# A change to a kernel

A Trainium2 kernel in raw Bass. Each change is traced through the code before it is run; then its result is given, and at the end why.

## The inputs

The reference program's inputs, by name, type and shape:

~~~text
x: float32 [128, 64, 128]
ctx_1024: float32 [128, 64, 128]
mask_1xS2_if1: int32 [1, 64]
L0_xattn_ln1_g: float32 [128]
L0_xattn_ln1_b: float32 [128]
L0_xattn_w_qkv: float32 [384, 128]
L0_xattn_w_prj1: float32 [128, 128]
L0_xattn_b_prj1: float32 [128]
L0_xattn_ln2_g: float32 [128]
L0_xattn_ln2_b: float32 [128]
L0_xattn_w_q: float32 [128, 128]
L0_xattn_w_kv: float32 [256, 128]
L0_xattn_w_prj2: float32 [128, 128]
L0_xattn_b_prj2: float32 [128]
L0_xattn_ln3_g: float32 [128]
L0_xattn_ln3_b: float32 [128]
L0_xattn_w_fc1: float32 [512, 128]
L0_xattn_b_fc1: float32 [512]
L0_xattn_w_fc2: float32 [128, 512]
L0_xattn_b_fc2: float32 [128]
L1_xattn_norm_w: float32 [128]
L1_xattn_Wq: float32 [128, 128]
L1_xattn_Wkv: float32 [256, 128]
L1_xattn_Wo: float32 [128, 128]
L2_xattn_Wqkv: float32 [128, 384]
L2_xattn_Wo1: float32 [128, 128]
L2_xattn_bo1: float32 [128]
L2_xattn_g1: float32 [128]
L2_xattn_b1: float32 [128]
L2_xattn_Wq: float32 [128, 128]
L2_xattn_Wk: float32 [128, 128]
L2_xattn_Wv: float32 [128, 128]
L2_xattn_Wo2: float32 [128, 128]
L2_xattn_bo2: float32 [128]
L2_xattn_g2: float32 [128]
L2_xattn_b2: float32 [128]
L2_xattn_W1: float32 [128, 512]
L2_xattn_bf1: float32 [512]
L2_xattn_W2: float32 [512, 128]
L2_xattn_bf2: float32 [128]
L2_xattn_g3: float32 [128]
L2_xattn_b3: float32 [128]
L3_xattn_Wqkv: float32 [128, 384]
L3_xattn_bqkv: float32 [384]
L3_xattn_Wos: float32 [128, 128]
L3_xattn_bos: float32 [128]
L3_xattn_Wq: float32 [128, 128]
L3_xattn_bq: float32 [128]
L3_xattn_Wkv: float32 [128, 256]
L3_xattn_bkv: float32 [256]
L3_xattn_Woc: float32 [128, 128]
L3_xattn_boc: float32 [128]
L3_xattn_W1: float32 [128, 512]
L3_xattn_b1: float32 [512]
L3_xattn_W2: float32 [512, 128]
L3_xattn_b2: float32 [128]
~~~

## The kernel

This version passes the check below. Parts that the changes do not touch are left out, as marked.

~~~python
from contextlib import ExitStack
import numpy as np
import concourse.bass as bass
from concourse import mybir
F32 = mybir.dt.float32
BF16 = mybir.dt.bfloat16
I32 = mybir.dt.int32
ALU = mybir.AluOpType
ACT = mybir.ActivationFunctionType
AX_X = mybir.AxisListType.X
P = 128
SEQS, LEN, DIM = 128, 64, 128
HEADS, HD = 16, 8
HID = 512
PAIRS = SEQS * LEN // P
STREAMS = 16
ROUNDS = PAIRS // STREAMS
LAYERS = 7
PER_ROUND = LAYERS * STREAMS
UNITS = PER_ROUND * ROUNDS
QUADS, SLOTS = 4, 4
HALVES = 2
HCH = HID // P
RING = 4
LAG = 1
QKV, TURN_IN, STATS = 2, 3, 4
VALUES, OUT = 2, 3
MLP_TURN, UP, DOWN = 4, 5, 6
FIRST = 24
SCALE = float(HD) ** -0.5
MASKED = -1e30
MLP_H_STEP = 5
L0_SELF, L0_CROSS, L1_CROSS, L2_SELF, L2_CROSS, L3_SELF, L3_CROSS = range(LAYERS)
CROSS = {L0_CROSS, L1_CROSS, L2_CROSS, L3_CROSS}
PRE_NORM = {L0_SELF: 1e-5, L0_CROSS: 1e-5, L1_CROSS: 1e-6, L3_SELF: 1e-6, L3_CROSS: 1e-6}
POST_NORM = {L2_SELF: (0, 1e-5), L2_CROSS: (1, 1e-5)}
MLP = {L0_CROSS: 0, L2_CROSS: 1, L3_CROSS: 2}
MLP_PRE_NORM = {L0_CROSS: 1e-5, L3_CROSS: 1e-6}
MLP_POST_NORM = {L2_CROSS: (2, 1e-6)}
GELU = {L0_CROSS: ACT.Gelu, L2_CROSS: ACT.Gelu, L3_CROSS: ACT.Gelu_apprx_tanh}
MASK = {L0_SELF: 0, L2_SELF: 1, L2_CROSS: 2}
QK_BIAS = {L0_SELF: 12, L0_CROSS: 14, L3_SELF: 16, L3_CROSS: 18}
N_BIAS = 20
KV_ROW, KV_HOME = 2 * SLOTS * P, SLOTS - 1
Q_COLS, K_COLS, V_COLS = slice(0, P), slice(P, 2 * P), slice(2 * P, 3 * P)
CTX_TURN, H_TURN, ATTN_TURN, MLP_TURNED = range(4)
def stream_of(j):
    return j % STREAMS
def behind(j):
    return LAG * STREAMS * (j % 2)
def layer_of(j):
    return (j - behind(j)) % PER_ROUND // STREAMS
def round_of(j):
    return (j - behind(j)) // PER_ROUND
def in_program(n):
    return behind(n) <= n < UNITS + behind(n)
def exists(r, j):
    return not isinstance(r, int) or in_program(PER_ROUND * r + j)
def has_mlp(r, j):
    return exists(r, j) and layer_of(j) in MLP
def turns_of(n):
    return [part for part, there in ((H_TURN, in_program(n + TURN_IN)), (ATTN_TURN, in_program(n - VALUES)),
                                     (MLP_TURNED, in_program(n - MLP_TURN) and layer_of(n - MLP_TURN) in MLP))
            if there]
class Norm:
    def __init__(self, sb, name, eps, steps, root):
        self.stats = sb(f"{name}_stats", [P, RING, 6])
        self.mean_var = sb(f"{name}_mean_var", [P, RING, 2])
        self.mean_sq = sb(f"{name}_mean_sq", [P, RING])
        self.var_eps = sb(f"{name}_var_eps", [P, RING])
        self.rstd = sb(f"{name}_rstd", [P, RING])
        self.normed = sb(f"{name}_normed", [P, RING, DIM])
        self.eps, self.steps, self.root = eps, steps, root
class Signal:
    def __init__(self, sem, per_layer=1, ring=1):
        self.sem = sem
        self.per_layer = [per_layer.get(layer, 0) if isinstance(per_layer, dict) else per_layer
                          for layer in range(LAYERS)]
        self.ring = ring
        self.round = STREAMS // ring * sum(self.per_layer)
        self.table = {}
    def total(self, n):
        if n not in self.table:
            self.table[n] = sum(self.per_layer[layer_of(i)] for i in range(n % self.ring, n + 1, self.ring)
                                if in_program(i))
        return self.table[n]
    def at(self, r, j, m=None):
        short = 0 if m is None else m - self.per_layer[layer_of(j)]
        if isinstance(r, int):
            return self.total(PER_ROUND * r + j) + short
        return r * self.round + (self.total(j) + short)
class PhaseSignal:
    def __init__(self, sem, happens):
        self.sem, self.happens = sem, happens
        self.table = {}
    def total(self, n):
        if n not in self.table:
            self.table[n] = sum(self.happens(i) for i in range(-STATS, n + 1))
        return self.table[n]
    def at(self, r, j):
        if isinstance(r, int):
            return self.total(PER_ROUND * r + j)
        return r * PER_ROUND + self.total(j)
def build(nc, a, out):
    ctx = ExitStack()
    with ctx:
        def sb(name, shape, dt=F32):
            return ctx.enter_context(nc.sbuf_tensor(name, shape, dt))
        def sem(name):
            return ctx.enter_context(nc.semaphore(name))
        def signal(name, per_layer=1, ring=1):
            return Signal(sem(name), per_layer, ring)
        ident = sb("ident", [P, P])
        ident_bf = sb("ident_bf", [P, LEN], BF16)
        causal = sb("causal", [P, LEN])
        rope_cos = sb("rope_cos", [P, LEN])
        rope_sin = sb("rope_sin", [P, LEN])
        w_q = sb("w_q", [P, LAYERS, DIM])
        w_k = sb("w_k", [P, LAYERS, DIM])
        w_v = sb("w_v", [P, LAYERS, DIM])
        w_o = sb("w_o", [P, LAYERS, DIM])
# ... lines 122 to 124 left out
        w_2 = sb("w_2", [P, len(MLP), HCH, DIM])
# ... lines 126 to 133 left out
        mask_bias = sb("mask_bias", [P, 3, LEN], BF16)
# ... lines 135 to 151 left out
        x_bias = sb("x_bias", [P, STREAMS, DIM])
# ... lines 153 to 157 left out
        kv_dram = nc.dram_tensor("kv_dram", (RING, (P + 1) * KV_ROW), F32).ap()
        row_max = sb("row_max", [P, HEADS])
        shifted = sb("shifted", [P, 2, HALVES, 512])
        probs = sb("probs", [P, HALVES, 4, P])
        pv_sb = sb("pv_sb", [P, HALVES, P])
        recip = sb("recip", [P, HEADS])
        attn = sb("attn", [P, DIM])
        turned = sb("turned", [P, 4, P])
        gelu = sb("gelu", [P, HCH, P])
        minus_half = sb("minus_half", [P, 1])
        eps = {1e-5: sb("eps_5", [P, 1]), 1e-6: sb("eps_6", [P, 1])}
        rope_a = sb("rope_a", [P, 2, P])
        rope_b = sb("rope_b", [P, 2, P])
        def banks(name, n=1):
            return ctx.enter_context(nc.psum_tensor(name, [P, n, 512] if n > 1 else [P, 512], F32))
        ps_scores = banks("ps_scores", QUADS)
        ps_scores_t = banks("ps_scores_t")
        ps_out = banks("ps_out")
        ps_wide = banks("ps_wide")
        ps_turn = banks("ps_turn")
# ... lines 178 to 185 left out
        def turns_there(n):
            return 1 if turns_of(n) else 0
# ... lines 188 to 204 left out
        attn_ready = signal("attn_ready")
        residual_done = signal("residual_done")
        mlp_residual_done = signal("mlp_residual_done", with_mlp)
# ... lines 208 to 224 left out
        rope_v_ready = signal("rope_v_ready", {L1_CROSS: 1})
# ... lines 226 to 240 left out
        def k_windows(c):
            lead = KV_HOME * P
            rows = kv_dram[c, lead:lead + P * KV_ROW].rearrange("(m x) -> m x", x=SLOTS * KV_ROW)
            return rows[:, 0:SLOTS * (KV_ROW - P)].rearrange("m (s y) -> m s y", s=SLOTS)[:, :, 0:SLOTS * P]
        def kv_rows(c):
            return kv_dram[c, 0:P * KV_ROW].rearrange("(p n x) -> p n x", n=2 * SLOTS, x=P)
# ... lines 247 to 249 left out
        def of_round(dram, r, s):
            if isinstance(r, int):
                return dram[r, s]
            return dram[bass.ds(r, 1), s, :, :].rearrange("r p c -> (r p) c")
        BODY = range(FIRST, FIRST + PER_ROUND)
        LAST = range(FIRST, PER_ROUND + LAG * STREAMS + DOWN + 2)
        def rounds(eng, phase):
            for j in range(-STATS, FIRST):
                phase(0, j)
            with eng.Fori(0, ROUNDS - 1) as r:
                for j in BODY:
                    phase(r, j)
            for j in LAST:
                phase(ROUNDS - 1, j)
        def pre_source(j):
            return (x_in if layer_of(j) == L0_SELF else x)[:, stream_of(j), :]
        def turned_parts(r, j):
            if isinstance(r, int):
                return turns_of(PER_ROUND * r + j)
            return [H_TURN, ATTN_TURN] + ([MLP_TURNED] if layer_of(j - MLP_TURN) in MLP else [])
        def load_count(r, j):
            return r * 16 + 16 * (round_of(j) + 1)
        def first_round(r, j):
            return isinstance(r, int) and PER_ROUND * r + j < STREAMS + behind(j)
        def attention_x(layer):
            return post_x_ready if layer in POST_NORM else residual_done
        def last_x(layer):
            if layer in MLP:
                return mlp_post_x_ready if layer in MLP_POST_NORM else mlp_residual_done
            return attention_x(layer)
        def col(name, lo=0):
            return a[name][lo:lo + P].unsqueeze(1)
        def row(name):
            return a[name].unsqueeze(0).to_broadcast([P, DIM])
        def chunks(name, n):
            return a[name].rearrange("(n p) c -> p n c", p=P) if n > 1 else a[name]
# ... lines 286 to 298 left out
        N_FIRST = len(loads)
# ... lines 300 to 328 left out
        N_LOADS = len(loads)
        def load_constants(eng, which):
            for n in range(which, N_LOADS, 3):
                done = (first_in_pool if n < N_FIRST else consts_in_pool) if which == 2 else \
                       (first_in if n < N_FIRST else consts_in)
                eng.dma_start(*loads[n]).then_inc(done, 16)
        pool_first, pool_all = len(range(2, N_FIRST, 3)), len(range(2, N_LOADS, 3))
        def wait_first_loads(eng):
            eng.wait_ge(first_in, 16 * (N_FIRST - pool_first))
            eng.wait_ge(first_in_pool, 16 * pool_first)
        def wait_other_loads(eng):
            eng.wait_ge(consts_in, 16 * (N_LOADS - N_FIRST - (pool_all - pool_first)))
            eng.wait_ge(consts_in_pool, 16 * (pool_all - pool_first))
        def by_row(cols):
            return cols.rearrange("p (g d n) -> p g n d", n=SLOTS, d=HD)
        def by_head(cols):
            return cols.rearrange("p (g n d) -> p g n d", n=SLOTS, d=HD)
        def by_parity(cols):
            return cols.rearrange("p (e d h) -> p h e d", e=2, d=HD)
        def by_pair(cols):
            return cols.rearrange("p (h e d) -> p h e d", e=2, d=HD)
# ... lines 350 to 355 left out
        def setup_psum(n):
            bank = ps_scores[:, n // 4, :] if n < 4 * QUADS else ps_scores_t[:, :]
            return bank[:, (n % 4) * P:(n % 4 + 1) * P]
        N_MEM = 13
        STORED_0 = 1
        with nc.Block() as block:
            @block.sync
            def _(sp):
# ... lines 364 to 381 left out
                def load_next(r, j, n):
                    s = stream_of(j)
                    sp.wait_ge(x_bias_ready.sem, x_bias_ready.at(r, j))
                    sp.dma_start(x_in[:, s, :], of_round(x_dram, n, s)).then_inc(x_loaded[s], 16)
                    sp.wait_ge(turns_ready.sem, turns_ready.at(r, j - TURN_IN))
                    sp.dma_start(ctx_in[:, s, :], of_round(ctx_dram, n, s)).then_inc(ctx_loaded[s], 16)
                def store(r, j, n):
                    s = stream_of(j)
                    sp.wait_ge(mlp_residual_done.sem, mlp_residual_done.at(r, j))
                    sp.dma_start(of_round(out_dram, n, s), x[:, s, :]).then_inc(stored[s], 16)
                sp.wait_ge(zeroed, 1)
# ... lines 393 to 398 left out
                def phase(r, j, this, following):
                    if exists(r, j + QKV):
                        spread(r, j + QKV)
                    i = j - FIRST
                    if following is not None and i >= 0 and layer_of(i) == L0_SELF and in_program(i):
                        load_next(r, i, following)
                    i = j - DOWN - 1
                    if exists(r, i) and layer_of(i) == L3_CROSS:
                        store(r, i, this)
# ... lines 408 to 418 left out
            def _(pool):
                load_constants(pool, 2)
                pool.memset(zeros[:, :], 0.0).then_inc(zeroed, 1)
                pool.memset(b_o_rows[:, L1_CROSS, :], 0.0).then_inc(setup_mem, 1)
                pool.memset(biases[:, N_BIAS - len(QK_BIAS) * 2:], 0.0).then_inc(setup_mem, 1)
                pool.memset(bias_wide[:, :], 0.0).then_inc(setup_mem, 1)
# ... lines 425 to 430 left out
                def inverse_root(r, j, norm):
                    b = j % RING
                    var = norm.mean_sq[:, b:b + 1] if layer_of(j) == L1_CROSS else norm.mean_var[:, b, 1:2]
                    pool.wait_ge(norm.steps.sem, norm.steps.at(r, j))
                    pool.tensor_tensor(norm.var_eps[:, b:b + 1], var, eps[norm.eps[layer_of(j)]][:, :],
                                       ALU.add).then_inc(norm.root.sem, 1)
                    pool.wait_ge(norm.root.sem, norm.root.at(r, j, 1))
                    pool.tensor_tensor(norm.rstd[:, b:b + 1], norm.var_eps[:, b:b + 1], minus_half[:, :],
                                       ALU.pow).then_inc(norm.root.sem, 1)
                def normalised(r, j, norm, src, rms=False):
                    b = j % RING
                    if not rms:
                        pool.tensor_tensor(norm.normed[:, b, :], src, norm.mean_var[:, b, 0:1]
                                           .to_broadcast([P, DIM]), ALU.subtract).then_inc(norm.root.sem, 1)
                        src = norm.normed[:, b, :]
                    pool.wait_ge(norm.root.sem, norm.root.at(r, j, 2 if rms else 3))
                    return pool.tensor_tensor(norm.normed[:, b, :], src, norm.rstd[:, b:b + 1]
                                              .to_broadcast([P, DIM]), ALU.mult)
                def pre_norm_end(r, j):
                    layer = layer_of(j)
                    if layer in PRE_NORM:
                        inverse_root(r, j, pre_norm)
                        normalised(r, j, pre_norm, pre_source(j), rms=layer == L1_CROSS) \
                            .then_inc(h_ready.sem, 1)
                def mlp_norm_end(r, j):
                    if layer_of(j) in MLP_PRE_NORM:
                        inverse_root(r, j, mlp_norm)
                        normalised(r, j, mlp_norm, x[:, stream_of(j), :]) \
                            .then_inc(mlp_h_ready.sem, MLP_H_STEP)
                def post_norm_end(r, j, norm, g, ready):
                    s, b = stream_of(j), j % RING
                    inverse_root(r, j, norm)
                    normalised(r, j, norm, x[:, s, :]).then_inc(norm.root.sem, 1)
                    pool.wait_ge(norm.root.sem, norm.root.at(r, j, 4))
                    pool.tensor_tensor(norm.normed[:, b, :], norm.normed[:, b, :], post_g[:, g, :],
                                       ALU.mult).then_inc(norm.root.sem, 1)
                    pool.wait_ge(norm.root.sem, norm.root.at(r, j, 5))
                    pool.tensor_tensor(x[:, s, :], norm.normed[:, b, :], post_b[:, g, :],
                                       ALU.add).then_inc(ready.sem, 1)
                def attention_bias(r, j):
                    layer, s = layer_of(j), stream_of(j)
                    if layer == L0_SELF:
                        pool.wait_ge(x_loaded[s], load_count(r, j))
                        src = x_in
                        if not first_round(r, j):
                            pool.wait_ge(mlp_residual_done.sem, mlp_residual_done.at(r, j - STREAMS))
                    else:
                        before = last_x(layer_of(j - STREAMS))
# ... lines 479 to 482 left out
                def mlp_bias(r, j):
                    layer, s = layer_of(j), stream_of(j)
                    pool.wait_ge(attention_x(layer).sem, attention_x(layer).at(r, j))
                    pool.tensor_tensor(x_bias[:, s, :], x[:, s, :], b_2_rows[:, MLP[layer], :],
                                       ALU.add).then_inc(mlp_x_bias_ready.sem, 1)
                def phase(r, j):
                    out, down = j - OUT, j - DOWN
                    if exists(r, j + 1):
                        attention_bias(r, j + 1)
                    if exists(r, down) and layer_of(down) in MLP_POST_NORM:
                        post_norm_end(r, down, mlp_post_norm, MLP_POST_NORM[layer_of(down)][0], mlp_post_x_ready)
                    if exists(r, out) and layer_of(out) in POST_NORM:
                        post_norm_end(r, out, post_norm, POST_NORM[layer_of(out)][0], post_x_ready)
                    if has_mlp(r, out):
                        mlp_norm_end(r, out)
                        mlp_bias(r, out)
                    if exists(r, j + STATS):
                        pre_norm_end(r, j + STATS)
                rounds(pool, phase)
            @block.scalar
            def _(act):
# ... lines 504 to 507 left out
                def copy_turned(r, j):
                    act.wait_ge(turns_ready.sem, turns_ready.at(r, j))
                    if exists(r, j + TURN_IN) and layer_of(j + TURN_IN) == L0_SELF:
                        nc.scalar.copy(ctx_t[:, stream_of(j + TURN_IN), :], ps_turn[:, 0:P]).then_inc(ctx_turned, 1)
                    parts = turned_parts(r, j)
                    lo, hi = parts[0], parts[-1] + 1
                    nc.scalar.copy(turned[:, lo:hi, :], ps_turn[:, lo * P:hi * P]
                                   .rearrange("p (n t) -> p n t", t=P)).then_inc(turned_copied.sem, 1)
                def copy_rows(r, j):
                    act.wait_ge(qkv_ready.sem, qkv_ready.at(r, j))
                    nc.scalar.copy(qkv_rows[:, j % RING, :, :], ps_wide[:, 0:3 * P]
                                   .rearrange("p (n t) -> p n t", t=P)).then_inc(rows_ready.sem, 1)
                def copy_rope_v(r, j):
                    act.wait_ge(qkv_ready.sem, qkv_ready.at(r, j))
                    nc.scalar.copy(qkv_rows[:, j % RING, 2, :], ps_turn[:, 0:P]).then_inc(rope_v_ready.sem, 1)
                def copy_pv(r, j):
                    act.wait_ge(pv_ready.sem, pv_ready.at(r, j))
                    nc.scalar.copy(pv_sb[:, :, :], ps_out[:, 0:256].rearrange("p (u t) -> p u t", u=2)) \
                        .then_inc(pv_copied.sem, 1)
                def gelus(r, j):
                    act.wait_ge(hidden_ready.sem, hidden_ready.at(r, j))
                    nc.scalar.activation(gelu[:, :, :], ps_wide[:, :].rearrange("p (c t) -> p c t", c=HCH),
                                         GELU[layer_of(j)]).then_inc(gelu_ready.sem, 1)
                def exps(r, j, u):
                    act.wait_ge(scores_t_ready.sem, scores_t_ready.at(r, j, u + 1))
                    nc.scalar.activation(probs[:, u, :, :], ps_scores_t[:, :]
                                         .rearrange("p (h t) -> p h t", h=4), ACT.Exp,
                                         scale=SCALE).then_inc(probs_ready.sem, 1)
                def phase(r, j):
                    if exists(r, j - VALUES):
                        copy_pv(r, j - VALUES)
                    if exists(r, j - 1):
                        exps(r, j - 1, 0)
                    if exists(r, j + QKV):
                        if layer_of(j + QKV) == L1_CROSS:
                            copy_rope_v(r, j + QKV)
                        else:
                            copy_rows(r, j + QKV)
                    if exists(r, j - 1):
                        exps(r, j - 1, 1)
                    if has_mlp(r, j - UP):
                        gelus(r, j - UP)
                    if turned_parts(r, j):
                        copy_turned(r, j)
                rounds(act, phase)
            @block.tensor
            def _(pe):
                wait_first_loads(pe)
                for n in range(20):
                    ins = nc.tensor.transpose(setup_psum(n), raw[:, n, :], ident[:, :])
                ins.then_inc(setup_pe, 1)
                pe.wait_ge(setup_dve, SETUP_RAW_T)
                for i, (n, vec) in enumerate(((0, 1), (1, 1), (2, 1), (3, 3), (4, 5), (5, 5), (6, 5), (7, 5))):
                    ins = nc.tensor.matmul(ps_wide[:, i:i + 1], raw_t[:, n, :], vecs[:, vec:vec + 1],
                                           start=True, stop=True)
                ins.then_inc(setup_pe, 1)
                pe.wait_ge(setup_dve, SETUP_WIDE)
                for i, layer in enumerate((0, 5, 6)):
                    nc.tensor.matmul(ps_turn[:, i * P:(i + 1) * P], b_v_wide[:, i, :], w_o[:, layer, :],
                                     start=True, stop=True)
                ins = nc.tensor.matmul(ps_turn[:, 384:388], order[:, :], natural_b[:, :], start=True, stop=True)
                ins.then_inc(setup_pe, 1)
                pe.wait_ge(setup_dve, SETUP_BIAS)
                nc.tensor.transpose(ps_out[:, 0:P], bias_wide[:, :], ident[:, :]).then_inc(setup_pe, 1)
                pe.wait_ge(setup_dve, SETUP_DVE)
                pe.wait_ge(setup_mem, N_MEM)
                def scores(r, j):
# ... lines 575 to 581 left out
                        for b in range(2):
                            ins = nc.tensor.matmul(ps_scores[64 * b:64 * b + 64, g, 0:256],
                                                   qkv_rows[rows, c, 0, 64 * b:64 * b + 64],
                                                   k_slots[rows, c, :, 64 * b:64 * b + 64],
                                                   start=True, stop=layer not in MASK)
                    if layer in MASK:
                        for g in range(QUADS):
                            rows = slice(64 * (g // 2), 64 * (g // 2) + 64)
                            for b in range(2):
                                ins = nc.tensor.matmul(ps_scores[64 * b:64 * b + 64, g, 0:256],
                                                       ident_bf[rows, :],
                                                       mask_bias[rows, MASK[layer], :].unsqueeze(1)
                                                       .to_broadcast([64, SLOTS, LEN]),
                                                       start=False, stop=True)
                    ins.then_inc(scores_ready.sem, 1)
                def values(r, j):
                    c = j % RING
                    pe.wait_ge(v_landed[c].sem, v_landed[c].at(r, j))
                    pe.wait_ge(probs_ready.sem, probs_ready.at(r, j))
                    for u in range(HALVES):
                        for b in range(2):
                            for h in range(4):
                                ins = nc.tensor.matmul(ps_out[32 * h:32 * h + 32,
                                                              u * P + 64 * b:u * P + 64 * b + 64],
                                                       v_ones[:, c, b, :, 4 * u + h],
                                                       probs[:, u, h, 64 * b:64 * b + 64], start=True, stop=True)
                    ins.then_inc(pv_ready.sem, 1)
                def transposes(r, j, u):
                    pe.wait_ge(shifted_ready.sem, shifted_ready.at(r, j, u + 1))
                    if u:
                        pe.wait_ge(probs_ready.sem, probs_ready.at(r, j, 1))
                    for h in range(4):
                        ins = nc.tensor.transpose(ps_scores_t[:, h * P:(h + 1) * P],
                                                  shifted[:, j % 2, u, h * P:(h + 1) * P], ident[:, :])
                    ins.then_inc(scores_t_ready.sem, 1)
                def turned_free(r, j):
                    pe.wait_ge(turned_copied.sem, turned_copied.at(r, j - 1))
                def wide_read(r, j):
                    if exists(r, j):
                        if layer_of(j) == L1_CROSS:
                            pe.wait_ge(rope_steps.sem, rope_steps.at(r, j))
                        else:
                            pe.wait_ge(rows_ready.sem, rows_ready.at(r, j))
                def qkv(r, j):
                    layer = layer_of(j)
                    tokens = turned[:, H_TURN, :]
                    kv_tokens = ctx_t[:, stream_of(j), :] if layer in CROSS else tokens
                    if exists(r, j - 1) and layer_of(j - 1) == L1_CROSS:
                        pe.wait_ge(rope_steps.sem, rope_steps.at(r, j - 1))
                    biased = layer in QK_BIAS
                    if biased:
                        nc.tensor.matmul(ps_wide[:, 0:2 * P], bias_parts[:, :],
                                         bias_sel_bf[:, QK_BIAS[layer]:QK_BIAS[layer] + 2].unsqueeze(2)
                                         .to_broadcast([P, 2, P]), start=True, stop=False)
                    nc.tensor.matmul(ps_wide[:, Q_COLS], w_q[:, layer, :], tokens, start=not biased, stop=not biased)
                    nc.tensor.matmul(ps_wide[:, K_COLS], w_k[:, layer, :], kv_tokens, start=not biased, stop=True)
                    if layer == L1_CROSS:
                        nc.tensor.matmul(ps_wide[:, 256:384], w_q_rot[:, :], tokens, start=True, stop=True)
                        nc.tensor.matmul(ps_wide[:, 384:512], w_k_rot[:, :], kv_tokens, start=True, stop=True) \
                            .then_inc(rope_in_ready.sem, 1)
                    dst = ps_turn[:, 0:P] if layer == L1_CROSS else ps_wide[:, V_COLS]
                    nc.tensor.matmul(dst, kv_tokens, w_v[:, layer, :], start=True, stop=True).then_inc(qkv_ready.sem, 1)
                def turn_bank_free(r, j):
                    if exists(r, j + QKV) and layer_of(j + QKV) == L1_CROSS:
                        pe.wait_ge(rope_v_ready.sem, rope_v_ready.at(r, j + QKV))
                    if not turned_parts(r, j - 1):
                        pe.wait_ge(residual_done.sem, residual_done.at(r, j - 1 - OUT))
                        pe.wait_ge(mlp_residual_done.sem, mlp_residual_done.at(r, j - 1 - DOWN))
                def mlp_down(r, j):
                    pe.wait_ge(gelu_ready.sem, gelu_ready.at(r, j))
                    for c in range(HCH):
                        ins = nc.tensor.matmul(ps_turn[:, 256:384], gelu[:, c, :], w_2[:, MLP[layer_of(j)], c, :],
                                               start=c == 0, stop=c == HCH - 1)
                    ins.then_inc(mlp_y_ready.sem, 1)
                def project(r, j):
                    nc.tensor.matmul(ps_turn[:, P:2 * P], turned[:, ATTN_TURN, :], w_o[:, layer_of(j), :],
                                     start=True, stop=True).then_inc(y_ready.sem, 1)
                def pv_t(r, j):
                    pe.wait_ge(pv_copied.sem, pv_copied.at(r, j))
                    for u in range(HALVES):
                        ins = nc.tensor.transpose(ps_out[:, 256 + u * P:256 + (u + 1) * P], pv_sb[:, u, :],
                                                  ident[:, :])
                    ins.then_inc(pv_t_ready.sem, 1)
                def mlp_up(r, j):
                    m = MLP[layer_of(j)]
                    wide_read(r, j + UP + QKV)
                    nc.tensor.matmul(ps_wide[:, :], bias_parts[:, :], bias_sel_bf[:, m * HCH:(m + 1) * HCH]
                                     .unsqueeze(2).to_broadcast([P, HCH, P]), start=True, stop=False)
                    for c in range(HCH):
                        ins = nc.tensor.matmul(ps_wide[:, c * P:(c + 1) * P], w_1[:, m, c * P:(c + 1) * P],
                                               turned[:, MLP_TURNED, :], start=False,
                                               stop=c == HCH - 1)
                    ins.then_inc(hidden_ready.sem, 1)
                def turns(r, j):
                    pe.wait_ge(residual_done.sem, residual_done.at(r, j - OUT))
                    pe.wait_ge(mlp_residual_done.sem, mlp_residual_done.at(r, j - DOWN))
                    if has_mlp(r, j - MLP_TURN):
                        unit = j - MLP_TURN
                        layer = layer_of(unit)
                        if layer in MLP_PRE_NORM:
                            pe.wait_ge(mlp_h_ready.sem, mlp_h_ready.at(r, unit))
                            src = mlp_norm.normed[:, unit % RING, :]
                        else:
                            pe.wait_ge(attention_x(layer).sem, attention_x(layer).at(r, unit))
                            src = x[:, stream_of(unit), :]
                        ins = nc.tensor.transpose(ps_turn[:, 384:512], src, ident[:, :])
                    if exists(r, j + TURN_IN):
                        unit = j + TURN_IN
                        layer, s = layer_of(unit), stream_of(unit)
                        if layer in PRE_NORM:
                            pe.wait_ge(h_ready.sem, h_ready.at(r, unit))
                            src = pre_norm.normed[:, unit % RING, :]
                        else:
                            if layer_of(unit - STREAMS) in POST_NORM:
                                pe.wait_ge(post_x_ready.sem, post_x_ready.at(r, unit - STREAMS))
                            src = x[:, s, :]
                        if layer == L0_SELF:
                            pe.wait_ge(ctx_loaded[s], load_count(r, unit))
                            nc.tensor.transpose(ps_turn[:, 0:P], ctx_in[:, s, :], ident[:, :])
                        ins = nc.tensor.transpose(ps_turn[:, P:2 * P], src, ident[:, :])
                    if exists(r, j - VALUES):
                        pe.wait_ge(attn_ready.sem, attn_ready.at(r, j - VALUES))
                        ins = nc.tensor.transpose(ps_turn[:, 256:384], attn[:, :], ident[:, :])
                    ins.then_inc(turns_ready.sem, 1)
                def phase(r, j):
                    if exists(r, j):
                        scores(r, j)
                    if exists(r, j - VALUES):
                        values(r, j - VALUES)
                    if exists(r, j - 1):
                        transposes(r, j - 1, 0)
                    turned_free(r, j)
                    if exists(r, j + QKV):
                        qkv(r, j + QKV)
                    if exists(r, j - VALUES):
                        pv_t(r, j - VALUES)
                    turn_bank_free(r, j)
                    if has_mlp(r, j - DOWN):
                        mlp_down(r, j - DOWN)
                    if exists(r, j - OUT):
                        project(r, j - OUT)
                    if exists(r, j - 1):
                        transposes(r, j - 1, 1)
                    if has_mlp(r, j - UP):
                        mlp_up(r, j - UP)
                    if turned_parts(r, j):
                        turns(r, j)
                rounds(pe, phase)
            @block.vector
            def _(dve):
                v = nc.vector
                for rows, one, zero in ((slice(0, 64), 16, 24), (slice(64, 128), 24, 16)):
                    v.memset(v_ones[rows, :, :, one:one + HD, :], 1.0).then_inc(setup_mem, 1)
                    v.memset(v_ones[rows, :, :, zero:zero + HD, :], 0.0).then_inc(setup_mem, 1)
                    v.memset(v_ones[rows, :, :, 24 - one:32 - one, :], 0.0).then_inc(setup_mem, 1)
                wait_first_loads(dve)
                for s in range(STREAMS):
                    v.memset(x[:, s, 0:1], 0.0).then_inc(stored[s], STORED_0)
                done = [0]
                def step(ins):
                    done[0] += 1
                    ins.then_inc(setup_dve, 1)
                def settle():
                    dve.wait_ge(setup_dve, done[0])
                dve.wait_ge(setup_pe, 1)
                def like(dst, src):
                    if len(dst.shape) == 2:
                        return src
                    return by_pair(src) if dst.shape[2] == 2 else by_head(src)
# ... lines 751 to 773 left out
                    step(v.tensor_copy(dst[:, :, 1, :], src[:, :, 0, :]))
                for i in range(4):
                    step(v.tensor_copy(by_parity(w_v[:, 3 + i, :]), by_pair(natural[:, 8 + i, :])))
                for i in range(8):
                    w = w_k if i % 2 else w_q
                    step(v.tensor_copy(by_row(w[:, 3 + i // 2, :]), by_head(natural[:, i, :])))
                for half in range(2):
                    rows = slice(64 * half, 64 * half + 64)
                    step(v.tensor_copy(ident_bf[rows, :], ident[rows, 64 * half:64 * half + 64]))
                step(v.tensor_copy(bias_sel_bf[:, :], bias_sel[:, :]))
                step(v.tensor_copy(mask_f[:, :], mask_int[:, :]))
                settle()
                step(v.tensor_tensor(valid[:, :], causal[:, :], mask_f[:, :], ALU.mult))
                settle()
                for i, src in enumerate((causal, valid, mask_f)):
                    step(v.tensor_scalar(mask_bias[:, i, :], src[:, :], -1.0, -MASKED, ALU.add, ALU.mult))
                dve.wait_ge(setup_pe, 3)
                step(v.tensor_copy(biases[:, 16:20], ps_turn[:, 384:388]))
                settle()
                for i in range(3):
                    step(v.tensor_copy(bias_wide[:, 32 * i:32 * i + N_BIAS], biases[:, :]))
                assert done[0] == SETUP_BIAS, done[0]
                for i, layer in enumerate((0, 5, 6)):
# ... lines 797 to 812 left out
                def norm_begin(r, j, norm, src):
                    b = j % RING
                    v.bn_stats(norm.stats[:, b, :], src)
                    dve.drain()
                    v.bn_aggr(norm.mean_var[:, b, :], norm.stats[:, b, :]).then_inc(norm.steps.sem, 1)
                    if layer_of(j) == L1_CROSS:
                        dve.wait_ge(norm.steps.sem, norm.steps.at(r, j, 1))
                        v.scalar_tensor_tensor(out=norm.mean_sq[:, b:b + 1], in0=norm.mean_var[:, b, 0:1],
                                               scalar=norm.mean_var[:, b, 0:1], in1=norm.mean_var[:, b, 1:2],
                                               op0=ALU.mult, op1=ALU.add).then_inc(norm.steps.sem, 1)
                def pre_norm_begin(r, j):
                    layer, s = layer_of(j), stream_of(j)
                    if layer not in PRE_NORM:
                        return
                    if layer == L0_SELF:
                        dve.wait_ge(x_loaded[s], load_count(r, j))
                    else:
                        before = last_x(layer_of(j - STREAMS))
                        dve.wait_ge(before.sem, before.at(r, j - STREAMS))
                    dve.wait_ge(h_ready.sem, h_ready.at(r, j - RING))
                    norm_begin(r, j, pre_norm, pre_source(j))
                def mlp_norm_begin(r, j):
                    if layer_of(j) in MLP_PRE_NORM:
                        dve.wait_ge(residual_done.sem, residual_done.at(r, j))
                        dve.wait_ge(mlp_h_ready.sem, mlp_h_ready.at(r, j - RING))
                        norm_begin(r, j, mlp_norm, x[:, stream_of(j), :])
                def rope_products(r, j):
                    dve.wait_ge(rope_in_ready.sem, rope_in_ready.at(r, j))
                    cos = rope_cos[:, :].unsqueeze(1).to_broadcast([P, 2, LEN])
                    sin = rope_sin[:, :].unsqueeze(1).to_broadcast([P, 2, LEN])
                    def two(t):
                        return t.rearrange("p (b t) -> p b t", b=2)
                    for i in range(2):
                        v.tensor_tensor(two(rope_a[:, i, :]), two(ps_wide[:, i * P:(i + 1) * P]), cos,
                                        ALU.mult).then_inc(rope_steps.sem, 1)
                        v.tensor_tensor(two(rope_b[:, i, :]), two(ps_wide[:, 256 + i * P:384 + i * P]), sin,
                                        ALU.mult).then_inc(rope_steps.sem, 1)
                def rope_sum(r, j):
                    dve.wait_ge(rope_steps.sem, rope_steps.at(r, j))
                    v.tensor_tensor(qkv_rows[:, j % RING, 0:2, :], rope_a[:, :, :], rope_b[:, :, :],
                                    ALU.add).then_inc(rope_ready.sem, 1)
                def maxima(r, j):
                    dve.wait_ge(scores_ready.sem, scores_ready.at(r, j))
                    v.tensor_reduce(row_max[:, :].rearrange("p (g n) -> p g n", n=SLOTS),
                                    ps_scores[:, :, 0:256].rearrange("p g (n k) -> p g n k", k=LEN),
                                    AX_X, ALU.max).then_inc(max_done.sem, 1)
                def shift(r, j, u):
                    dve.wait_ge(max_done.sem, max_done.at(r, j))
                    v.tensor_tensor(shifted[:, j % 2, u, :].rearrange("p (g n k) -> p g n k", n=SLOTS, k=LEN),
                                    ps_scores[:, 2 * u:2 * u + 2, 0:256].rearrange("p g (n k) -> p g n k", k=LEN),
                                    row_max[:, 8 * u:8 * u + 8].rearrange("p (g n) -> p g n", n=SLOTS).unsqueeze(3)
                                    .to_broadcast([P, 2, SLOTS, LEN]), ALU.subtract).then_inc(shifted_ready.sem, 1)
                def normalise(r, j):
                    dve.wait_ge(pv_t_ready.sem, pv_t_ready.at(r, j))
                    view = ps_out[:, 256:512].rearrange("p (h w e d) -> p h w e d", w=2, e=2, d=HD)
                    v.reciprocal(recip[:, :].rearrange("p (h e) -> p h e", e=2),
                                 view[:, :, 1, :, 0]).then_inc(recip_done.sem, 1)
                    dve.wait_ge(recip_done.sem, recip_done.at(r, j))
                    v.tensor_tensor(attn[:, :].rearrange("p (h e d) -> p h e d", e=2, d=HD), view[:, :, 0, :, :],
                                    recip[:, :].rearrange("p (h e) -> p h e", e=2).unsqueeze(3)
                                    .to_broadcast([P, HEADS // 2, 2, HD]), ALU.mult).then_inc(attn_ready.sem, 1)
                def residual(r, j):
                    layer, s = layer_of(j), stream_of(j)
                    dve.wait_ge(y_ready.sem, y_ready.at(r, j))
                    dve.wait_ge(x_bias_ready.sem, x_bias_ready.at(r, j))
                    if layer == L0_SELF:
                        dve.wait_ge(stored[s], r * 16 + 16 * round_of(j) + STORED_0)
                    v.tensor_tensor(x[:, s, :], ps_turn[:, P:2 * P], x_bias[:, s, :],
                                    ALU.add).then_inc(residual_done.sem, 1)
                    if layer in POST_NORM:
                        dve.wait_ge(residual_done.sem, residual_done.at(r, j))
                        dve.wait_ge(post_x_ready.sem, post_x_ready.at(r, j - RING))
                        norm_begin(r, j, post_norm, x[:, s, :])
                def mlp_residual(r, j):
                    layer, s = layer_of(j), stream_of(j)
                    dve.wait_ge(mlp_y_ready.sem, mlp_y_ready.at(r, j))
                    dve.wait_ge(y_ready.sem, y_ready.at(r, j + DOWN - OUT))
                    dve.wait_ge(mlp_x_bias_ready.sem, mlp_x_bias_ready.at(r, j))
                    v.tensor_tensor(x[:, s, :], ps_turn[:, 256:384], x_bias[:, s, :],
                                    ALU.add).then_inc(mlp_residual_done.sem, 1)
                    if layer in MLP_POST_NORM:
                        dve.wait_ge(mlp_residual_done.sem, mlp_residual_done.at(r, j))
                        dve.wait_ge(mlp_post_x_ready.sem, mlp_post_x_ready.at(r, j - RING))
                        norm_begin(r, j, mlp_post_norm, x[:, s, :])
                def phase(r, j):
                    rope = exists(r, j + QKV) and layer_of(j + QKV) == L1_CROSS
                    if exists(r, j):
                        maxima(r, j)
                        shift(r, j, 0)
                    if rope:
                        rope_products(r, j + QKV)
                    if exists(r, j):
                        shift(r, j, 1)
                    if exists(r, j - VALUES):
                        normalise(r, j - VALUES)
                    if has_mlp(r, j - DOWN):
                        mlp_residual(r, j - DOWN)
                    if exists(r, j - OUT):
                        residual(r, j - OUT)
                    if rope:
                        rope_sum(r, j + QKV)
                    if has_mlp(r, j - OUT):
                        mlp_norm_begin(r, j - OUT)
                    if exists(r, j + STATS):
                        pre_norm_begin(r, j + STATS)
                rounds(dve, phase)
SETUP_RAW_T = 8
SETUP_WIDE = SETUP_RAW_T + 9 + 11 + 4 + 3
SETUP_BIAS = SETUP_WIDE + 4 + 12 + 4 + 1 + 3 + 1 + 3
SETUP_DVE = SETUP_BIAS + 3 + 7
def constants():
    c = np.arange(P)
    row_of = c // (SLOTS * HD) * (SLOTS * HD) + c % HD * SLOTS + c // HD % SLOTS
    half = HD // 2
    inv_freq = (np.float32(1.0) / np.float32(10000.0) ** (np.arange(half, dtype=np.float32) / np.float32(half))).astype(np.float32)
    angle = (np.arange(LEN, dtype=np.float32)[None, :] * inv_freq[(c // SLOTS % half)][:, None]).astype(np.float32)
    bias = np.arange(N_BIAS)
    return {
        "c_biases": ((c[:, None] % 32 == bias[None, :]) & (c[:, None] < 96)).astype(np.float32),
        "c_ident": np.eye(P, dtype=np.float32),
        "c_order": (row_of[:, None] == c[None, :]).astype(np.float32),
        "c_causal": ((c[:, None] % LEN) >= np.arange(LEN)[None, :]).astype(np.float32),
        "c_cos": np.cos(angle).astype(np.float32),
        "c_sin": np.sin(angle).astype(np.float32),
    }
def kernel(**inputs):
# ... lines 939 to 942 left out
    for name, value in {**inputs, **constants()}.items():
        value = np.ascontiguousarray(value)
        arrays[f"in_{name}"] = value
        aps[name] = nc.dram_tensor(f"in_{name}", value.shape, mybir.dt.from_np(value.dtype),
                                   kind="ExternalInput").ap()
    out = nc.dram_tensor("out_0", (SEQS, LEN, DIM), F32, kind="ExternalOutput").ap()
# ... lines 949 to 952 left out
~~~

## The check

Each version is built for the chip and then run in the instruction-level simulator with its race detector on. The run must end, and the outputs must be finite and agree with the reference within bounds. A version can fail by a data race, a semaphore race, a deadlock, NaN or inf, wrong values, a read of memory that it has not written, or a refusal by the build. The simulator fills memory that was never written with NaN and refuses most reads of bytes that still belong to an earlier tile.

## Change 1, to the kernel above

~~~diff
--- before.py
+++ after.py
@@ -24,8 +24,8 @@
 RING = 4
 LAG = 1
 QKV, TURN_IN, STATS = 2, 3, 4
-VALUES, OUT = 2, 3
-MLP_TURN, UP, DOWN = 4, 5, 6
+VALUES, TURN_OUT, OUT = 2, 3, 4
+MLP_TURN, UP, DOWN = 5, 6, 7
 FIRST = 24
 SCALE = float(HD) ** -0.5
 MASKED = -1e30
@@ -59,7 +59,7 @@
 def has_mlp(r, j):
     return exists(r, j) and layer_of(j) in MLP
 def turns_of(n):
-    return [part for part, there in ((H_TURN, in_program(n + TURN_IN)), (ATTN_TURN, in_program(n - VALUES)),
+    return [part for part, there in ((H_TURN, in_program(n + TURN_IN)), (ATTN_TURN, in_program(n - TURN_OUT)),
                                      (MLP_TURNED, in_program(n - MLP_TURN) and layer_of(n - MLP_TURN) in MLP))
             if there]
 class Norm:
@@ -111,7 +111,8 @@
         def signal(name, per_layer=1, ring=1):
             return Signal(sem(name), per_layer, ring)
         ident = sb("ident", [P, P])
-        ident_bf = sb("ident_bf", [P, LEN], BF16)
+        half_ident = sb("half_ident", [P, 2, LEN], BF16)
+        half_mask = sb("half_mask", [P, 2, 3, LEN], BF16)
         causal = sb("causal", [P, LEN])
         rope_cos = sb("rope_cos", [P, LEN])
         rope_sin = sb("rope_sin", [P, LEN])
@@ -161,7 +162,7 @@
         probs = sb("probs", [P, HALVES, 4, P])
         pv_sb = sb("pv_sb", [P, HALVES, P])
         recip = sb("recip", [P, HEADS])
-        attn = sb("attn", [P, DIM])
+        attn = sb("attn", [P, 2, DIM])
         turned = sb("turned", [P, 4, P])
         gelu = sb("gelu", [P, HCH, P])
         minus_half = sb("minus_half", [P, 1])
@@ -585,18 +586,20 @@
                                                    k_slots[rows, c, :, 64 * b:64 * b + 64],
                                                    start=True, stop=layer not in MASK)
                     if layer in MASK:
-                        for g in range(QUADS):
-                            rows = slice(64 * (g // 2), 64 * (g // 2) + 64)
-                            for b in range(2):
-                                ins = nc.tensor.matmul(ps_scores[64 * b:64 * b + 64, g, 0:256],
-                                                       ident_bf[rows, :],
-                                                       mask_bias[rows, MASK[layer], :].unsqueeze(1)
-                                                       .to_broadcast([64, SLOTS, LEN]),
-                                                       start=False, stop=True)
+                        for half in range(2):
+                            for g in range(QUADS):
+                                rows = slice(32 * g, 32 * g + 32)
+                                for b in range(2):
+                                    ins = nc.tensor.matmul(ps_scores[64 * b:64 * b + 64, g, 0:256],
+                                                           half_ident[rows, half, :],
+                                                           half_mask[rows, half, MASK[layer], :].unsqueeze(1)
+                                                           .to_broadcast([32, SLOTS, LEN]),
+                                                           start=False, stop=half == 1)
                     ins.then_inc(scores_ready.sem, 1)
                 def values(r, j):
                     c = j % RING
                     pe.wait_ge(v_landed[c].sem, v_landed[c].at(r, j))
+                    pe.wait_ge(attn_ready.sem, attn_ready.at(r, j - 1))
                     pe.wait_ge(probs_ready.sem, probs_ready.at(r, j))
                     for u in range(HALVES):
                         for b in range(2):
@@ -639,14 +642,14 @@
                         nc.tensor.matmul(ps_wide[:, 256:384], w_q_rot[:, :], tokens, start=True, stop=True)
                         nc.tensor.matmul(ps_wide[:, 384:512], w_k_rot[:, :], kv_tokens, start=True, stop=True) \
                             .then_inc(rope_in_ready.sem, 1)
-                    dst = ps_turn[:, 0:P] if layer == L1_CROSS else ps_wide[:, V_COLS]
+                    dst = ps_wide[:, V_COLS]
+                    if layer == L1_CROSS:
+                        residuals_read(r, j - QKV)
+                        dst = ps_turn[:, 0:P]
                     nc.tensor.matmul(dst, kv_tokens, w_v[:, layer, :], start=True, stop=True).then_inc(qkv_ready.sem, 1)
-                def turn_bank_free(r, j):
-                    if exists(r, j + QKV) and layer_of(j + QKV) == L1_CROSS:
-                        pe.wait_ge(rope_v_ready.sem, rope_v_ready.at(r, j + QKV))
-                    if not turned_parts(r, j - 1):
-                        pe.wait_ge(residual_done.sem, residual_done.at(r, j - 1 - OUT))
-                        pe.wait_ge(mlp_residual_done.sem, mlp_residual_done.at(r, j - 1 - DOWN))
+                def residuals_read(r, j):
+                    pe.wait_ge(residual_done.sem, residual_done.at(r, j - OUT))
+                    pe.wait_ge(mlp_residual_done.sem, mlp_residual_done.at(r, j - DOWN))
                 def mlp_down(r, j):
                     pe.wait_ge(gelu_ready.sem, gelu_ready.at(r, j))
                     for c in range(HCH):
@@ -673,8 +676,9 @@
                                                stop=c == HCH - 1)
                     ins.then_inc(hidden_ready.sem, 1)
                 def turns(r, j):
-                    pe.wait_ge(residual_done.sem, residual_done.at(r, j - OUT))
-                    pe.wait_ge(mlp_residual_done.sem, mlp_residual_done.at(r, j - DOWN))
+                    residuals_read(r, j)
+                    if exists(r, j + QKV) and layer_of(j + QKV) == L1_CROSS:
+                        pe.wait_ge(rope_v_ready.sem, rope_v_ready.at(r, j + QKV))
                     if has_mlp(r, j - MLP_TURN):
                         unit = j - MLP_TURN
                         layer = layer_of(unit)
@@ -699,9 +703,8 @@
                             pe.wait_ge(ctx_loaded[s], load_count(r, unit))
                             nc.tensor.transpose(ps_turn[:, 0:P], ctx_in[:, s, :], ident[:, :])
                         ins = nc.tensor.transpose(ps_turn[:, P:2 * P], src, ident[:, :])
-                    if exists(r, j - VALUES):
-                        pe.wait_ge(attn_ready.sem, attn_ready.at(r, j - VALUES))
-                        ins = nc.tensor.transpose(ps_turn[:, 256:384], attn[:, :], ident[:, :])
+                    if exists(r, j - TURN_OUT):
+                        ins = nc.tensor.transpose(ps_turn[:, 256:384], attn[:, (j - TURN_OUT) % 2, :], ident[:, :])
                     ins.then_inc(turns_ready.sem, 1)
                 def phase(r, j):
                     if exists(r, j):
@@ -711,15 +714,16 @@
                     if exists(r, j - 1):
                         transposes(r, j - 1, 0)
                     turned_free(r, j)
+                    if not turned_parts(r, j - 1):
+                        residuals_read(r, j - 1)
+                    if has_mlp(r, j - DOWN):
+                        mlp_down(r, j - DOWN)
+                    if exists(r, j - OUT):
+                        project(r, j - OUT)
                     if exists(r, j + QKV):
                         qkv(r, j + QKV)
                     if exists(r, j - VALUES):
                         pv_t(r, j - VALUES)
-                    turn_bank_free(r, j)
-                    if has_mlp(r, j - DOWN):
-                        mlp_down(r, j - DOWN)
-                    if exists(r, j - OUT):
-                        project(r, j - OUT)
                     if exists(r, j - 1):
                         transposes(r, j - 1, 1)
                     if has_mlp(r, j - UP):
@@ -777,9 +781,9 @@
                 for i in range(8):
                     w = w_k if i % 2 else w_q
                     step(v.tensor_copy(by_row(w[:, 3 + i // 2, :]), by_head(natural[:, i, :])))
-                for half in range(2):
-                    rows = slice(64 * half, 64 * half + 64)
-                    step(v.tensor_copy(ident_bf[rows, :], ident[rows, 64 * half:64 * half + 64]))
+                for g in range(QUADS):
+                    for half in range(2):
+                        step(v.tensor_copy(half_ident[32 * g:32 * g + 32, half, :], ident[32 * half:32 * half + 32, 0:64]))
                 step(v.tensor_copy(bias_sel_bf[:, :], bias_sel[:, :]))
                 step(v.tensor_copy(mask_f[:, :], mask_int[:, :]))
                 settle()
@@ -787,6 +791,11 @@
                 settle()
                 for i, src in enumerate((causal, valid, mask_f)):
                     step(v.tensor_scalar(mask_bias[:, i, :], src[:, :], -1.0, -MASKED, ALU.add, ALU.mult))
+                settle()
+                for g in range(QUADS):
+                    for half in range(2):
+                        step(v.tensor_copy(half_mask[32 * g:32 * g + 32, half, :, :],
+                                           mask_bias[32 * half:32 * half + 32, :, :]))
                 dve.wait_ge(setup_pe, 3)
                 step(v.tensor_copy(biases[:, 16:20], ps_turn[:, 384:388]))
                 settle()
@@ -868,7 +877,7 @@
                     v.reciprocal(recip[:, :].rearrange("p (h e) -> p h e", e=2),
                                  view[:, :, 1, :, 0]).then_inc(recip_done.sem, 1)
                     dve.wait_ge(recip_done.sem, recip_done.at(r, j))
-                    v.tensor_tensor(attn[:, :].rearrange("p (h e d) -> p h e d", e=2, d=HD), view[:, :, 0, :, :],
+                    v.tensor_tensor(attn[:, j % 2, :].rearrange("p (h e d) -> p h e d", e=2, d=HD), view[:, :, 0, :, :],
                                     recip[:, :].rearrange("p (h e) -> p h e", e=2).unsqueeze(3)
                                     .to_broadcast([P, HEADS // 2, 2, HD]), ALU.mult).then_inc(attn_ready.sem, 1)
                 def residual(r, j):
@@ -899,16 +908,16 @@
                     if exists(r, j):
                         maxima(r, j)
                         shift(r, j, 0)
+                    if has_mlp(r, j - DOWN):
+                        mlp_residual(r, j - DOWN)
+                    if exists(r, j - OUT):
+                        residual(r, j - OUT)
                     if rope:
                         rope_products(r, j + QKV)
                     if exists(r, j):
                         shift(r, j, 1)
                     if exists(r, j - VALUES):
                         normalise(r, j - VALUES)
-                    if has_mlp(r, j - DOWN):
-                        mlp_residual(r, j - DOWN)
-                    if exists(r, j - OUT):
-                        residual(r, j - OUT)
                     if rope:
                         rope_sum(r, j + QKV)
                     if has_mlp(r, j - OUT):
@@ -918,7 +927,7 @@
                 rounds(dve, phase)
 SETUP_RAW_T = 8
 SETUP_WIDE = SETUP_RAW_T + 9 + 11 + 4 + 3
-SETUP_BIAS = SETUP_WIDE + 4 + 12 + 4 + 1 + 3 + 1 + 3
+SETUP_BIAS = SETUP_WIDE + 4 + 12 + 10 + 1 + 11 + 1 + 3
 SETUP_DVE = SETUP_BIAS + 3 + 7
 def constants():
     c = np.arange(P)
~~~

### Trace

1. The diff, in order.
   - Constants: `TURN_OUT = 3`, `OUT` 3→4, `MLP_TURN, UP, DOWN` to 5, 6, 7.
   - `turns_of`: the attention turn follows `TURN_OUT`.
   - SBUF: `ident_bf` becomes `half_ident` [P,2,64] and `half_mask` [P,2,3,64]; `attn` gets two slots.
   - `scores`: mask matmuls of K=32, in two halves, into `ps_scores`.
   - `values`: gains a wait on `attn_ready` of j-1.
   - `qkv`: `residuals_read` before the rope V write to `ps_turn`; `turn_bank_free` goes.
   - `turns`: takes the rope wait and loses the `attn_ready` wait.
   - PE phase: `mlp_down` and `project` move before `qkv`.
   - DVE setup: 8+8 copies, one `settle`, new `SETUP_BIAS`.
   - `normalise` writes `attn[j % 2]`; DVE residuals move ahead of `rope_products`.

2. Setup counts. The old 4 was two identity copies plus `bias_sel_bf` and `mask_f`; now 8+2=10. The old 3 becomes 3+8=11. Both match `SETUP_BIAS`. `settle()` separates the `mask_bias` writes from the `half_mask` reads, and PE waits for `SETUP_DVE` before using either. `ident` is covered by `wait_first_loads`. Shapes [32,64] and [32,3,64] agree on both sides.

3. Mask arithmetic. For g=2, half=1, rows 64:96: `half_ident[64+p,1,c]` is 1 at c=32+p, and `half_mask[64+p,1]` is mask row 32+p. The two halves together add mask rows 0..63 to queries 0..63. Formerly g=2,3 used rows 64:128; every b used both row sets, and `causal` repeats modulo 64. The load of `mask_int` is not printed, but the old use gives the same queries both copies. Each bank g now takes one mask row tile, 32g. The first lines of `scores` are left out, so the score tile's rows and its entry waits cannot be quoted. Accumulation keeps `start=False`, with `stop` on half 1. The sizes are K=32, M=64, N=256, within one bank.

4. `attn` slots. Unit n is written in DVE phase n+2 and read by PE in phase n+3. Overwriting by n+2 waits for `pv_t_ready` of n+2, issued in PE phase n+4 after that read; the Trainium skill's TensorE page states that matmuls complete in program order. The slot is free.

5. Does the read have its wait? In the middle, phase p runs `values(p-2)`, which waits `attn_ready.at(r, p-3)`: exactly the unit that `turns(p)` reads. Where p-2 is not in the program, the line is absent.
   - Start: evens 0..14 exist, odds only from 17. At p=3 unit 0 is read and `values(1)` is missing. `turns(3)` waits `h_ready` of unit 6; Pool produces that after `pre_norm_begin(6)`, last in DVE phase 2, behind `normalise(0)` and a `dve.drain()`. Unit 14 at p=17 uses unit 20, layer 1, in `PRE_NORM`: the same chain.
   - End: evens stop at 446, odds at 463. Units 447..457 have n+6 ≤ 463, layer 6, with pre-norm, so `h_ready` closes them.
   - Units 459, 461, 463 have no H turn. At p=466, `has_mlp(461)` makes `turns` wait for `mlp_h_ready` of 461, begun in DVE phase 465 after `normalise(463)`. The wait on `mlp_residual_done` of 459, from DVE phase 466, covers it too.

6. `ps_out` bank. `values(p-2)` overwrites a bank whose columns 256:512 DVE read for unit p-3. The new `attn_ready` wait closes it; ACT's read is behind `pv_copied` in `pv_t`. No cycle: `normalise(p-3)` needs only PE phase p-1.

7. `ps_turn` bank. `turned_free` waits for ACT's copy of phase p-1; `turns(p-1)` already waited for DVE's residuals, or the explicit `residuals_read(p-1)` does. Then `mlp_down` and `project` write. `mlp_residual` waits `y_ready` of j+3, which is p-4, so it does not read during `project`. A rope V write first waits `residuals_read(p)`, and `turns` waits `rope_v_ready`; between them PE writes only `ps_out`, `ps_scores_t` and `ps_wide`.

8. Can `residuals_read` inside `qkv` deadlock? DVE phase p needs `scores(p)`, then `mlp_y_ready` and `y_ready`, all issued before `qkv`; the residuals now precede `rope_products`. The Pool inputs date from phases p-3 and p-5. No cycle.

9. Parity changes which phases have turns. Even phases 0..12 now have none, since n+3 and n-3 are odd units below 16. The H turn of unit p+3 and the attention of p-3 share odd phases; `qkv(p+2)` and `project(p-4)` use the copy from phase p-1. Odd phases from 453 have none either. At p=456, `residuals_read(455)` covers `project(451)` from phase 455 before `mlp_down(449)` writes.

10. Loop-form counts. The smallest index from DOWN is 24-7=17, in the steady range. `load_next` uses `turns_ready.at(r, i-3)` from index -3: for r=1, i=0 the target is 112+1=113. With phases -2,0,..,12 missing, phase n gives n-4, so 113 comes at phase 117 rather than 109. That is a late wait, and SP is at phase 136 by then, so it neither races nor blocks.

11. Stores: i=j-8 runs 16..127 over the body, covering every layer-6 unit (evens 96..110, odds 113..127). LAST ends at j=136, phase 472; unit 463 is stored at 471.

12. `ps_wide`. `qkv` after `gelus`: the copy wait covers ACT phase p-1, and where that phase has no copy (odd, from 453), `mlp_down` now waits `gelu_ready` before the next `qkv`. `mlp_up` still calls `wide_read` for p+2. `turned[MLP_TURNED]` is copied at unit+5 and read at unit+6. Closed.

13. Other rings. `mlp_norm.normed` is written at unit+4, read at unit+5 and rewritten at unit+8, behind that phase's residual and `y_ready`. `x_bias` and `x` reuse at unit+16 waits for `last_x`, done by unit+7. SBUF grows by about 1.4 KiB; the total cannot be formed.

14. Weighing: no fault is found in the printed lines. The riskiest access is the read of `attn` without its own wait, closed by `pe.wait_ge(attn_ready.sem, attn_ready.at(r, j - 1))` and, at the edges, by `h_ready` and `mlp_h_ready`. The residual doubt is the hidden part of `scores`. The forecast is a pass.

Verdict before the run: it passes the check (chance of passing: 85 in 100).

### Result

The version passed the check. It also gave the right result on a Trainium2 chip.

## Why change 1 passed

A near version failed with a data race:

~~~text
PsumBankConflict: PSUM bank conflict (core 0): PE WRITE(ps_scores) and the earlier PE WRITE(ps_scores) both use PSUM bank 0, partitions 0-31, and nothing orders them: the earlier instruction is PE instruction #50 and engine PE is only synchronized with PE instructions through #39. PSUM collision: two Tensor Engine matmuls from different row tiles (stationary operands at SBUF partitions 0 and 32, tiling mode 32x64) write the same PSUM bank quadrant (partitions 0-63 and 0-63) without ordering. The PE array runs different row tiles of one tiling mode concurrently; on trn2 this is NRT error 1004 (PSUM_COLLISION) at 4 or more fp32 columns per matmul and silently wrong sums at 1-2 columns.
[cut]
~~~

From that version to this one (the hunks that bear on the fault; 14 others are left out):

~~~diff
--- before.py
+++ after.py
@@ -112,5 +112,6 @@
             return Signal(sem(name), per_layer, ring)
         ident = sb("ident", [P, P])
-        ident_bf = sb("ident_bf", [P, LEN], BF16)
+        half_ident = sb("half_ident", [P, 2, LEN], BF16)
+        half_mask = sb("half_mask", [P, 2, 3, LEN], BF16)
         causal = sb("causal", [P, LEN])
         rope_cos = sb("rope_cos", [P, LEN])
@@ -588,10 +589,9 @@
                         for half in range(2):
                             for g in range(QUADS):
-                                t = g ^ half
-                                rows = slice(32 * t, 32 * t + 32)
+                                rows = slice(32 * g, 32 * g + 32)
                                 for b in range(2):
                                     ins = nc.tensor.matmul(ps_scores[64 * b:64 * b + 64, g, 0:256],
-                                                           ident_bf[rows, :],
-                                                           mask_bias[rows, MASK[layer], :].unsqueeze(1)
+                                                           half_ident[rows, half, :],
+                                                           half_mask[rows, half, MASK[layer], :].unsqueeze(1)
                                                            .to_broadcast([32, SLOTS, LEN]),
                                                            start=False, stop=half == 1)
@@ -778,7 +782,7 @@
                     w = w_k if i % 2 else w_q
                     step(v.tensor_copy(by_row(w[:, 3 + i // 2, :]), by_head(natural[:, i, :])))
-                for half in range(2):
-                    rows = slice(64 * half, 64 * half + 64)
-                    step(v.tensor_copy(ident_bf[rows, :], ident[rows, 64 * half:64 * half + 64]))
+                for g in range(QUADS):
+                    for half in range(2):
+                        step(v.tensor_copy(half_ident[32 * g:32 * g + 32, half, :], ident[32 * half:32 * half + 32, 0:64]))
                 step(v.tensor_copy(bias_sel_bf[:, :], bias_sel[:, :]))
                 step(v.tensor_copy(mask_f[:, :], mask_int[:, :]))
@@ -788,4 +792,9 @@
                 for i, src in enumerate((causal, valid, mask_f)):
                     step(v.tensor_scalar(mask_bias[:, i, :], src[:, :], -1.0, -MASKED, ALU.add, ALU.mult))
+                settle()
+                for g in range(QUADS):
+                    for half in range(2):
+                        step(v.tensor_copy(half_mask[32 * g:32 * g + 32, half, :, :],
+                                           mask_bias[32 * half:32 * half + 32, :, :]))
                 dve.wait_ge(setup_pe, 3)
                 step(v.tensor_copy(biases[:, 16:20], ps_turn[:, 384:388]))
~~~

The easiest place to break is the PSUM bank that the split mask matmuls share. For each g and b, both halves accumulate into `ps_scores[64 * b:64 * b + 64, g, 0:256]` with no wait between them.

The near version used `t = g ^ half` and `rows = slice(32 * t, 32 * t + 32)`. Bank 0 therefore took stationary rows 0:32 in half 0 and 32:64 in half 1. Its message matches: bank 0, mode 32x64, stationary operands at partitions 0 and 32. The pair is likely those two mask matmuls for b=0; the message does not name their source lines, and an earlier score matmul from row 0 is possible.

The deciding rule is in the message and in the Trainium skill's PSUM page: different row tiles of one tiling mode may not write one bank quadrant at the same time, and software must order them. In-order completion of matmuls does not remove this hazard.

Here `rows = slice(32 * g, 32 * g + 32)` holds for both halves, so each bank receives masks from one row tile. `half_ident` and `half_mask` copy both 32-row halves to every row tile, so the sum still covers 64 mask rows. The row choice of the score matmuls is in left-out lines; the pass shows no conflict with them. The version before the change also kept one mask row set per bank, `64 * (g // 2)`.

The trace in hindsight. Step 3 decided it: "Each bank g now takes one mask row tile, 32g" is the protecting fact, and its g=2, half=1 arithmetic recounts correctly. It never asked what two row tiles in one bank would do, and step 14 named the `attn` read as riskiest instead.

One false step. Step 10: "The smallest index from DOWN is 24-7=17". The store uses `j - DOWN - 1`, which gives 16, as step 11 says. It is harmless: unit 16 is layer 1, and only `L3_CROSS` stores.

Step 3 rested on left-out lines for the score rows and the copies of `mask_int`. The pass settles both doubts for the simulator, and the chip's right result supports them. The counts 10, 11, 113 and phase 117 hold.

To carry over. When a matmul's contraction is split into 32-row pieces that accumulate in one PSUM bank quadrant, check that every piece's stationary operand starts in the same row tile, or that a wait or an explicit drain orders the pieces.
